# A change to a kernel

A Trainium2 kernel in raw Bass. Each change is traced through the code before it is run; then its result is given, and at the end why.

## The inputs

From the reference program:

~~~python
kernel_name = 'mk_cond_seq_d4_seqx_r4_44f69a'
~~~

The reference program's inputs, by name, type and shape:

~~~text
x: float32 [16, 256, 256]
cond_1024: float32 [16, 256]
L0_cond_wq: float32 [256, 256]
L0_cond_wk: float32 [64, 256]
L0_cond_wv: float32 [64, 256]
L0_cond_wo: float32 [256, 256]
L0_cond_w1: float32 [1024, 256]
L0_cond_b1: float32 [1024]
L0_cond_w2: float32 [256, 1024]
L0_cond_b2: float32 [256]
L0_cond_wc: float32 [1536, 256]
L0_cond_bc: float32 [1536]
L1_cond_Wqkv: float32 [256, 768]
L1_cond_Wproj: float32 [256, 256]
L1_cond_bproj: float32 [256]
L1_cond_W1: float32 [256, 1024]
L1_cond_b1: float32 [1024]
L1_cond_W2: float32 [1024, 256]
L1_cond_b2: float32 [256]
L1_cond_g1: float32 [256]
L1_cond_be1: float32 [256]
L1_cond_g2: float32 [256]
L1_cond_be2: float32 [256]
L1_cond_Wada: float32 [256, 1536]
L1_cond_bada: float32 [1536]
L2_cond_Wqkv: float32 [256, 768]
L2_cond_bqkv: float32 [768]
L2_cond_Wproj: float32 [256, 256]
L2_cond_bproj: float32 [256]
L2_cond_W1: float32 [256, 1024]
L2_cond_b1: float32 [1024]
L2_cond_W2: float32 [1024, 256]
L2_cond_b2: float32 [256]
L2_cond_Wt: float32 [256, 1536]
L2_cond_bt: float32 [1536]
L2_cond_g1: float32 [256]
L2_cond_be1: float32 [256]
L2_cond_g2: float32 [256]
L2_cond_be2: float32 [256]
L3_cond_g1: float32 [256]
L3_cond_g2: float32 [256]
L3_cond_w_qkv: float32 [256, 768]
L3_cond_b_qkv: float32 [768]
L3_cond_w_ao: float32 [256, 256]
L3_cond_b_ao: float32 [256]
L3_cond_w_fc: float32 [256, 2048]
L3_cond_b_fc: float32 [2048]
L3_cond_w_fo: float32 [1024, 256]
L3_cond_b_fo: float32 [256]
L3_cond_w_t1: float32 [256, 512]
L3_cond_b_t1: float32 [512]
L3_cond_w_t2: float32 [256, 1024]
L3_cond_b_t2: float32 [1024]
~~~

## The kernel

This version passes the check below. Parts that the changes do not touch are left out, as marked.

~~~python
import numpy as np
import concourse.bass as bass
from concourse import mybir
from contextlib import ExitStack
F32 = mybir.dt.float32
F32R = mybir.dt.float32r
BF16 = mybir.dt.bfloat16
ALU = mybir.AluOpType
ACT = mybir.ActivationFunctionType
AX = mybir.AxisListType
P = 128
NL = 4
NSEQ = 16
T = 256
D = 256
H = 16
HD = D // H
DFF = 1024
NT = T // P
KD = D // P
NJ = DFF // P
HB = H // 2
STK = 48
ROWS = 64
RING = 4
STACKED = 16 * 4
SCRATCHED = 16 * 6
PRING = 8
NTILE = NL * NSEQ
SCALE = HD ** -0.5
MASKED = -1.0e30
EPS = (1e-5, 1e-5, 1e-5, float(np.finfo(np.float32).eps))
CAUSAL, ROPE = 1, 3
QKV_BIAS = (False, False, True, True)
WQ_COLS = (3 * D, 3 * D, 3 * D, 5 * D)
W1_COLS = (DFF, DFF, DFF, 2 * DFF)
V_SC1, V_SH1, V_SC2, V_SH2, V_G1, V_BE1, V_G2, V_BE2, V_BQ, V_BK, V_BV, V_BQR, V_BKR = range(0, 26, 2)
V_B1 = 26
V_T1 = 42
NVEC = 46
C_S1, C_B1, C_S2, C_B2 = 0, 2, 4, 6
H2T_AT = 8
CHUNK = 1024
def build(nc, a, out):
    ctx = ExitStack()
    with ctx:
        def sb(name, shape, dt=F32):
            return ctx.enter_context(nc.sbuf_tensor(name, shape, dt))
        def sem(name):
            return ctx.enter_context(nc.semaphore(name))
        X = sb("X", [P, NSEQ, NT, D])
        IDENT = sb("IDENT", [P, P])
        IDENTB = sb("IDENTB", [P, P], BF16)
        MASK = sb("MASK", [P, 2, 2, T], BF16)
        ROT = sb("ROT", [P, 2, T])
        VEC = sb("VEC", [P, NL, NVEC])
        COND = sb("COND", [P, NL, 8, NSEQ])
        HALF = sb("HALF", [P, NT])
        WQ = [[sb(f"WQ{p}{x}", [P, KD, max(WQ_COLS[p::2])], F32R) for x in "hl"] for p in range(2)]
        WO = [sb(f"WO{x}", [P, KD, D], F32R) for x in "hl"]
        RAW = [sb(f"RAW{i}", [P, CHUNK // 2]) for i in range(2)]
        XQ = sb("XQ", [P, NT, D])
        TOK = sb("TOK", [P, NT, D])
        ST1, ST2 = sb("ST1", [P, NT, 6]), sb("ST2", [P, NT, 6])
        MV1, MV2 = sb("MV1", [P, NT, 2]), sb("MV2", [P, NT, 2])
        RS1, RS2 = sb("RS1", [P, NT]), sb("RS2", [P, NT])
        TV = sb("TV", [P, NT])
        HF = sb("HF", [P, KD, T])
        H1 = [sb(f"H1{x}", [P, KD, T], F32R) for x in "hl"]
        H2 = [sb(f"H2{x}", [P, KD, T], F32R) for x in "hl"]
        QHL = sb("QHL", [P, 2, KD, T], F32R)
        KHL = sb("KHL", [P, 2, KD, T], F32R)
        QS = sb("QS", [P, HB, T], F32R)
        KS = sb("KS", [P, HB, T], F32R)
        V = sb("V", [P, NT, H, 32])
        NEGM = sb("NEGM", [P, NT, H])
        MT = sb("MT", [H, T], F32R)
        PR = sb("PR", [P, PRING, NT, T])
        OR = sb("OR", [P, 4, T])
        RZ = sb("RZ", [P, NT, H])
        G = sb("G", [P, RING, T])
        GH = [sb(f"GH{x}", [P, RING, T], F32R) for x in "hl"]
        GA = sb("GA", [P, 2, D])
        GM = sb("GM", [P, 2, D])
        B = ctx.enter_context(nc.psum_tensor("B", [P, 8, 512], F32))
        def bank(n, parts=2):
            return B[:, n, :].rearrange("p (a b) -> p a b", a=parts)
        sp_x, sp_const, sp_cw, sp_gs = sem("sp_x"), sem("sp_const"), sem("sp_cw"), sem("sp_gs")
        sp_raw = [sem("sp_raw0"), sem("sp_raw1")]
        sp_ga, sp_gm, sp_scr, sp_stk, sp_mt, sp_out = (sem("sp_" + x) for x in ("ga", "gm", "scr", "stk", "mt", "out"))
        pe_h1, pe_q, pe_k, pe_v, pe_s, pe_mt, pe_st, pe_pv, pe_ot1, pe_ot2, pe_wo, pe_h2, pe_up, pe_dn = (
            sem("pe_" + x) for x in ("h1", "q", "k", "v", "s", "mt", "st", "pv", "ot1", "ot2", "wo", "h2", "up", "dn"))
        ac_h1, ac_v, ac_mt, ac_exp, ac_o, ac_ot, ac_h2, ac_g, ac_w = (
            sem("ac_" + x) for x in ("h1", "v", "mt", "exp", "o", "ot", "h2", "g", "w"))
        dv_st1, dv_mv1, dv_xn1, dv_st2, dv_mv2, dv_xn2, dv_h1, dv_h2, dv_qh, dv_q, dv_kh, dv_k = (
            sem("dv_" + x) for x in ("st1", "mv1", "xn1", "st2", "mv2", "xn2", "h1", "h2", "qh", "q", "kh", "k"))
        dv_max, dv_rz, dv_on, dv_ot, dv_wo, dv_dn, dv_gh, dv_g, dv_rot, dv_rot2 = (
            sem("dv_" + x) for x in ("max", "rz", "on", "ot", "wo", "dn", "gh", "g", "rot", "rot2"))
        po_t1, po_rs1, po_t2, po_rs2, po_h1, po_h2, po_gl, po_xb1, po_x1, po_xb2, po_x2, po_w, po_init = (
            sem("po_" + x) for x in ("t1", "rs1", "t2", "rs2", "h1", "h2", "gl", "xb1", "x1", "xb2", "x2", "w", "init"))
        pc, cc, vc = sem("pe_cond"), sem("ac_cond"), sem("dv_cond")
        dv_init = sem("dv_init")
        q_scr = nc.dram_tensor("q_scratch", [3, HD, HB, KD, T], F32, kind="Internal").ap()
        k_scr = nc.dram_tensor("k_scratch", [3, HD, HB, KD, T], F32, kind="Internal").ap()
        g_scr = nc.dram_tensor("gate_scratch", [NL - 1, NSEQ, 4, D], F32, kind="Internal").ap()
        with ExitStack() as early:
            def esb(name, shape, dt=F32):
                return early.enter_context(nc.sbuf_tensor(name, shape, dt))
            CW = [esb(f"CW{l}", [P, KD, 6 * D]) for l in range(3)]
            CT1 = X[:, 8:10, :, :].rearrange("p s t d -> p s (t d)")
            CT2 = X[:, 10:14, :, :].rearrange("p (k s) t d -> p k (s t d)", k=KD)
            CT = esb("CT", [P, KD, NSEQ])
            SC = esb("SC", [P, KD, NSEQ])
            SLU = esb("SLU", [P, KD, NSEQ])
            Z3 = esb("Z3", [P, KD, NSEQ])
            U = esb("U", [P, 2, NSEQ])
            U2 = esb("U2", [P, 2, NSEQ])
            flat = PR[:].rearrange("p a b c -> p (a b c)")
            GR = flat[0:NSEQ, 0:12 * D].rearrange("p (l r d) -> p l r d", l=NL - 1, r=4)
            RB = [flat[0:NSEQ, 12 * D:16 * D].rearrange("p (r d) -> p r d", r=4), OR[0:NSEQ], G[0:NSEQ]]
# ... lines 121 to 125 left out
            def _(sp):
                sp.dma_start(CT[:], a["c_t"]).then_inc(sp_cw, 16)
                for l in range(3):
                    sp.dma_start(CW[l][:], a[f"cw{l}"].rearrange("(k p) n -> p k n", p=P)).then_inc(sp_cw, 16)
                sp.dma_start(CT1, a["cw_t1"].rearrange("(k p) n -> p k n", p=P)).then_inc(sp_cw, 16)
                sp.dma_start(CT2, a["cw_t2"].rearrange("(k p) n -> p k n", p=P)).then_inc(sp_cw, 16)
                sp.dma_start(VEC[:], a["vec"]).then_inc(sp_cw, 16)
                for l in range(3):
                    sp.dma_start(RB[l], a["rows"][l].partition_broadcast(NSEQ)).then_inc(sp_cw, 16)
                sp.dma_start(IDENT[:], a["ident"]).then_inc(sp_const, 16)
                sp.dma_start(ROT[:], a["rot"]).then_inc(sp_const, 16)
                sp.dma_start(MASK[:], a["mask"]).then_inc(sp_const, 16)
                sp.dma_start(IDENTB[:], a["ident_b"]).then_inc(sp_const, 16)
                x_in = a["x"].rearrange("s (t p) d -> p s t d", p=P)
                sp.dma_start(X[:, 0:8], x_in[:, 0:8]).then_inc(sp_x, 16)
                sp.wait_ge(vc, 10)
                sp.dma_start(g_scr.rearrange("l s r d -> s l r d"), GR).then_inc(sp_gs, 16)
                sp.wait_ge(pc, 5)
                sp.dma_start(X[:, 8:16], x_in[:, 8:16]).then_inc(sp_x, 16)
                sp.wait_ge(sp_gs, 16)
                sp.wait_ge(sp_x, 32)
                sp.wait_ge(sp_const, 64)
            @block.gpsimd
            def _(po):
                nc.gpsimd.memset(HALF[:], -0.5).then_inc(po_init, 1)
                nc.gpsimd.memset(QS[:].bitcast(F32), 0.0).then_inc(po_init, 1)
                nc.gpsimd.memset(KS[:].bitcast(F32), 1.0).then_inc(po_init, 1)
                nc.gpsimd.memset(V[:], 0.0).then_inc(po_init, 1)
                po.wait_ge(po_init, 4)
                nc.gpsimd.memset(V[:, :, :, HD:HD + 1], 1.0).then_inc(po_init, 1)
                po.wait_ge(po_init, 5)
            @block.scalar
            def _(ac):
                ac.wait_ge(sp_cw, 10 * 16)
                nc.scalar.activation(SC[:], CT[:], ACT.Silu).then_inc(cc, 1)
                ac.wait_ge(pc, 1)
                for k in range(KD):
                    nc.scalar.activation(SLU[:, k, :], t1tile[:, KD + k, :], ACT.Silu,
                                         bias=VEC[:, ROPE, V_T1 + KD + k:V_T1 + KD + k + 1]).then_inc(cc, 1)
            @block.tensor
            def _(pe):
                pe.wait_ge(sp_cw, 10 * 16)
                for f in range(2 * KD):
                    for k in range(KD):
                        last = nc.tensor.matmul(t1tile[:, f, :], CT1[:, k, f * P:(f + 1) * P], CT[:, k, :],
                                                start=(k == 0), stop=(k == KD - 1))
                last.then_inc(pc, 1)
                pe.wait_ge(cc, 1)
                for l in range(3):
                    for r, c0 in enumerate((2 * D, 5 * D)):
                        for k in range(KD):
                            last = nc.tensor.matmul(bank(2 + l)[0:NSEQ, r, :], SC[:, k, :], CW[l][:, k, c0:c0 + D],
                                                    start=(k == 0), stop=(k == KD - 1))
                    last.then_inc(pc, 1)
                for l in range(NL):
                    if l == ROPE:
                        pe.wait_ge(vc, 4)
                    w, m = (CT2, Z3) if l == ROPE else (CW[l], SC)
                    for c, c0 in enumerate(starts[l]):
                        for f in range(KD):
                            for k in range(KD):
                                last = nc.tensor.matmul(ctile[:, 8 * l + 2 * c + f, :],
                                                        w[:, k, c0 + f * P:c0 + (f + 1) * P], m[:, k, :],
                                                        start=(k == 0), stop=(k == KD - 1))
                last.then_inc(pc, 1)
            @block.vector
            def _(dv):
                n = [0]
                def chain(ins):
                    n[0] += 1
                    ins.then_inc(dv_init, 1)
                def settle():
                    dv.wait_ge(dv_init, n[0])
                dv.wait_ge(sp_cw, 10 * 16)
                dv.wait_ge(cc, 3)
                for k in range(KD):
                    nc.vector.scalar_tensor_tensor(Z3[:, k, :], t1tile[:, k, :], VEC[:, ROPE, V_T1 + k:V_T1 + k + 1],
                                                   SLU[:, k, :], ALU.add, ALU.mult).then_inc(vc, 2)
                for l in range(3):
                    dv.wait_ge(pc, 2 + l)
                    for r in range(2):
                        chain(nc.vector.tensor_tensor(GR[:, l, 2 * r, :], bank(2 + l)[0:NSEQ, r, :],
                                                      RB[l][:, 2 * r, :], ALU.add))
                settle()
                for l in range(3):
                    for r in range(2):
                        nc.vector.tensor_tensor(GR[:, l, 2 * r + 1, :], GR[:, l, 2 * r, :], RB[l][:, 2 * r + 1, :],
                                                ALU.mult).then_inc(vc, 1)
                dv.wait_ge(pc, 5)
                for l in range(NL):
                    for half, (sc, sh, g, be, cs, cb) in enumerate(((V_SC1, V_SH1, V_G1, V_BE1, C_S1, C_B1),
                                                                   (V_SC2, V_SH2, V_G2, V_BE2, C_S2, C_B2))):
                        for f in range(KD):
                            def vec(c):
                                return VEC[:, l, c + f:c + f + 1]
                            tile = 8 * l + 4 * half + f
                            chain(nc.vector.tensor_scalar(U[:, f, :], ctile[:, tile, :], vec(sc), 1.0, ALU.add, ALU.add))
                            chain(nc.vector.tensor_scalar(U2[:, f, :], ctile[:, tile + KD, :], vec(sh), None, ALU.add))
                            settle()
                            chain(nc.vector.tensor_scalar(COND[:, l, cs + f, :], U[:, f, :], vec(g), None, ALU.mult))
                            chain(nc.vector.scalar_tensor_tensor(COND[:, l, cb + f, :], U[:, f, :], vec(be), U2[:, f, :],
                                                                 ALU.mult, ALU.add))
                            settle()
        W1 = [sb(f"W1{x}", [P, KD, 2 * DFF], F32R) for x in "hl"]
        W2 = [sb(f"W2{x}", [P, NJ, D], F32R) for x in "hl"]
        HC = CHUNK // 2
# ... lines 232 to 287 left out
        def seq(s):
            return slice(s, s + 1) if isinstance(s, int) else bass.ds(s, 1)
        def at_least(eng, s, value):
            if not isinstance(value, int) or value > 0:
                eng.wait_ge(s, value)
        def apart(eng):
            eng.nop(nofuse=True)
        def steps(eng, body):
            t = -2
            for l in range(NL):
                lo = NSEQ * l + 2 + (l in (0, ROPE))
                hi = NSEQ * l + NSEQ - 2
                while t < lo:
                    body(Step(t, None))
                    t += 1
                with eng.Fori(lo, hi) as i:
                    body(Step(i, l))
                t = hi
            while t < NTILE + 2:
                body(Step(t, None))
                t += 1
        block = ctx.enter_context(nc.Block())
        @block.tensor
        def _(pe):
# ... lines 312 to 315 left out
            def project(dst, w, x):
                for k in range(KD):
                    last = product(dst, [v[:, k] for v in w], [v[:, k] for v in x], k == 0, k == KD - 1)
                return last
            def cols(w, c):
                return [v[:, :, c:c + P] for v in w]
            def weights(l, what):
                pe.wait_ge(ac_w, done[l, what])
                pe.wait_ge(po_w, done[l, what])
            def body(s):
                def scores(h):
                    a_, b = s.a, ROWS * (h // HB)
                    if h == 0:
                        pe.wait_ge(sp_stk, STACKED * (a_ + 1))
                        at_least(pe, ac_exp, H * s.na)
                    elif h >= 2:
                        pe.wait_ge(dv_max, H * a_ + h - 1)
                    for i in range(NT):
                        dst = bank(4 + h % 2)[:, i, :]
                        last = nc.tensor.matmul(dst, QS[b:b + STK, h % HB, i * P:(i + 1) * P], KS[b:b + STK, h % HB, :],
                                                start=True, stop=(s.la != CAUSAL))
                        if s.la == CAUSAL:
                            last = nc.tensor.matmul(dst, IDENTB[:], MASK[:, 0, i, :], start=False, stop=True)
                    last.then_inc(pe_s, 1)
                def up(j):
                    m, dst = s.m, bank(3 - j % 2)
                    if j == 0:
                        weights(s.lm, "1")
                        pe.wait_ge(dv_h2, m + 1)
                        pe.wait_ge(po_h2, m + 1)
                        at_least(pe, dv_k, s.nq)
                    elif j == 1:
                        at_least(pe, dv_k, s.nq)
                        at_least(pe, ac_v, s.nq)
                    elif s.lm == ROPE:
                        pe.wait_ge(dv_g, NJ * (m - NSEQ * ROPE) + j - 1)
                    else:
                        pe.wait_ge(ac_g, NJ * m + j - 1)
                    last = project(dst[:, 0, :], cols(W1, j * P), H2)
                    if s.lm == ROPE:
                        last = project(dst[:, 1, :], cols(W1, DFF + j * P), H2)
                    last.then_inc(pe_up, 1)
                def down(j):
                    m = s.m
                    if j == 0:
                        weights(s.lm, "2")
                        at_least(pe, dv_wo, s.r_done)
                        at_least(pe, ac_o, 2 * s.na)
                    pe.wait_ge(dv_gh, NJ * m + j + 1)
                    pe.wait_ge(po_gl, NJ * m + j + 1)
                    for i in range(NT):
                        for n, (x, y) in enumerate(((0, 0), (0, 1), (1, 0))):
                            last = nc.tensor.matmul(bank(7)[:, i, :], GH[x][:, j % RING, i * P:(i + 1) * P],
                                                    W2[y][:, j, :], start=(j == 0 and n == 0 and i == 0),
                                                    stop=(j == NJ - 1 and n == 2), skip_group_check=True)
                    last.then_inc(pe_dn, 1)
                def to_features(dst, src):
                    for f in range(KD):
                        for i in range(NT):
                            last = nc.tensor.transpose(dst[:, f, i * P:(i + 1) * P], src[:, i, f * P:(f + 1) * P], IDENT[:])
                    return last
                def outputs_to_tokens():
                    pe.wait_ge(ac_o, 2 * s.r + 2)
                    at_least(pe, ac_h2, s.nr)
                    at_least(pe, dv_q, s.nq)
                    for i in range(NT):
                        for g in range(4):
                            last = nc.tensor.transpose(bank(i, 4)[:, g, :], OR[:, g, i * P:(i + 1) * P], IDENT[:])
                        last.then_inc(pe_ot1, 1)
                def outputs_to_features():
                    pe.wait_ge(dv_on, 2 * s.r + 2)
                    to_features(bank(6), TOK).then_inc(pe_ot2, 1)
                def output_projection():
                    weights(s.lr, "o")
                    pe.wait_ge(ac_ot, s.r + 1)
                    pe.wait_ge(dv_ot, s.r + 1)
                    for i in range(NT):
                        for k in range(KD):
                            last = product(bank(7)[:, i, :], [x[:, k, i * P:(i + 1) * P] for x in H1],
                                           [w[:, k, :] for w in WO], k == 0, k == KD - 1)
                    last.then_inc(pe_wo, 1)
                def norm_1():
                    pe.wait_ge(dv_xn1, s.q + 1)
                    at_least(pe, dv_q, s.nq)
                    at_least(pe, dv_on, 2 * s.r_done)
                    to_features(bank(1), XQ).then_inc(pe_h1, 1)
                def norm_2():
                    pe.wait_ge(dv_xn2, s.r + 1)
                    to_features(bank(0), TOK).then_inc(pe_h2, 1)
                for j in range(NJ):
                    if s.r is not None:
                        if j == 1:
                            outputs_to_tokens()
                        if j == 3:
                            outputs_to_features()
                        if j == 5:
                            output_projection()
                    if j == 6 and s.q is not None:
                        norm_1()
                    if s.m is not None:
                        up(j)
                        if j >= 6:
                            down(j - 6)
                for h in range(H):
                    if s.a is not None:
                        scores(h)
                    if h % 2 == 1 and h // 2 + 2 < NJ and s.m is not None:
                        down(h // 2 + 2)
                    if h == H2T_AT and s.r is not None:
                        norm_2()
                if s.q is not None:
                    wq, rope = WQ[s.lq % 2], s.lq == ROPE
                    weights(s.lq, "q")
                    pe.wait_ge(dv_h1, s.q + 1)
                    pe.wait_ge(po_h1, s.q + 1)
                    for f in range(KD):
                        last = project(bank(1)[:, f, :], cols(wq, f * P), H1)
                    if rope:
                        at_least(pe, ac_h2, s.r_done)
                        for f in range(KD):
                            last = project(bank(0)[:, f, :], cols(wq, 3 * D + f * P), H1)
                    last.then_inc(pe_q, 1)
                if s.a is not None:
                    pe.wait_ge(dv_max, H * s.a + H)
                    at_least(pe, ac_ot, s.r_done)
                    at_least(pe, dv_ot, s.r_done)
                    for i in range(NT):
                        last = nc.tensor.transpose(B[0:H, 6, i * P:(i + 1) * P], NEGM[:, i, :], IDENT[:])
                    last.then_inc(pe_mt, 1)
                if s.q is not None:
                    if s.m is not None:
                        if s.lm == ROPE:
                            pe.wait_ge(dv_g, NJ * (s.m - NSEQ * ROPE) + NJ)
                        else:
                            pe.wait_ge(ac_g, NJ * s.m + NJ)
                    at_least(pe, ac_v, s.nq)
                    at_least(pe, dv_k, s.nq)
                    for f in range(KD):
                        last = project(bank(3)[:, f, :], cols(wq, D + f * P), H1)
                    if rope:
                        for f in range(KD):
                            last = project(bank(2)[:, f, :], cols(wq, 4 * D + f * P), H1)
                    last.then_inc(pe_k, 1)
                def values():
                    if rope:
                        pe.wait_ge(dv_k, s.q + 1)
                    for i in range(NT):
                        for k in range(KD):
                            last = product(bank(2)[:, i, :], [x[:, k, i * P:(i + 1) * P] for x in H1],
                                           [w[:, k, 2 * D:3 * D] for w in wq], k == 0, k == KD - 1)
                    last.then_inc(pe_v, 1)
                if s.q is not None and (s.a is None or not rope):
                    values()
                if s.a is not None:
                    a_ = s.a
                    def outputs(g):
                        pe.wait_ge(ac_exp, H * a_ + 4 * g + 4)
                        if g == 0:
                            pe.wait_ge(ac_v, a_ + 1)
                            pe.wait_ge(ac_mt, a_ + 1)
                        if g == 2:
                            at_least(pe, dv_dn, s.m_done)
                        for k in range(NT):
                            for j in range(4):
                                h = 4 * g + j
                                last = nc.tensor.matmul(bank(6 + g // 2)[32 * j:32 * j + 32, g % 2, :],
                                                        V[:, k, h, :], PR[:, h % PRING, k, :],
                                                        start=(k == 0), stop=(k == NT - 1))
                        last.then_inc(pe_pv, 1)
                    pe.wait_ge(sp_mt, 32 * (a_ + 1))
                    for h in range(H):
                        b = ROWS * (h // HB)
                        if h >= 2:
                            pe.wait_ge(ac_exp, H * a_ + h - 1)
                        for k in range(NT):
                            dst = bank(4 + h % 2)[:, k, :]
                            last = nc.tensor.matmul(dst, KS[b:b + ROWS, h % HB, k * P:(k + 1) * P],
                                                    QS[b:b + ROWS, h % HB, :], start=True, stop=(s.la != CAUSAL))
                            if s.la == CAUSAL:
                                last = nc.tensor.matmul(dst, IDENTB[:], MASK[:, 1, k, :], start=False, stop=True)
                        last.then_inc(pe_st, 1)
                        if h % 4 == 2 and h > 4:
                            outputs(h // 4 - 1)
                        if h == HB and s.q is not None and rope:
                            values()
                    outputs(3)
            steps(pe, body)
        @block.scalar
        def _(ac):
            def split_hi(l, what):
                for n in range(first[l, what], done[l, what]):
                    ac.wait_ge(sp_raw[n % 2], 16 * (n // 2 + 1))
                    nc.scalar.activation(order[n][1][0], raw_view(n), ACT.Copy).then_inc(ac_w, 1)
            def cond(s, layer, sequence, c):
                return COND[:, layer, c, seq(sequence)]
            def body(s):
                if s.m is None:
                    if s.r is not None:
                        outputs_hi(s)
                    modulate(s, s.q, s.lq, s.sq, 0)
                for j in range(NJ) if s.m is not None else ():
                    m = s.m
                    ac.wait_ge(pe_up, NJ * m + j + 1)
                    if j == 0:
                        at_least(ac, dv_k, s.nq)
                    at_least(ac, dv_gh, NJ * m + j + 1 - RING)
                    at_least(ac, po_gl, NJ * m + j + 1 - RING)
                    if s.lm == ROPE:
                        nc.scalar.activation(G[:, j % RING, :], bank(3 - j % 2)[:, 1, :], ACT.Silu,
                                             bias=VEC[:, ROPE, V_B1 + NJ + j:V_B1 + NJ + j + 1]).then_inc(ac_g, 1)
                    else:
                        nc.scalar.activation(G[:, j % RING, :], bank(3 - j % 2)[:, 0, :], ACT.Gelu,
                                             bias=VEC[:, s.lm, V_B1 + j:V_B1 + j + 1]).then_inc(ac_g, 1)
                    if j == 2 and s.r is not None:
                        outputs_hi(s)
                    if j == 5:
                        modulate(s, s.q, s.lq, s.sq, 0)
                modulate(s, s.r, s.lr, s.sr, 1)
                if s.a is not None:
                    a_ = s.a
                    ac.wait_ge(pe_mt, a_ + 1)
                    at_least(ac, sp_mt, 32 * s.na)
                    nc.scalar.activation(MT[:], B[0:H, 6, 0:T], ACT.Copy).then_inc(ac_mt, 1)
                    for h in range(H):
                        ac.wait_ge(pe_st, H * a_ + h + 1)
                        at_least(ac, pe_pv, 4 * a_ + h // 4 - 1)
                        nc.scalar.activation(PR[:, h % PRING, :, :], bank(4 + h % 2), ACT.Exp, scale=SCALE).then_inc(ac_exp, 1)
                        if h == 12:
                            evacuate(s, 0)
                    evacuate(s, 1)
                if s.q is not None:
                    ac.wait_ge(pe_v, s.q + 1)
                    at_least(ac, pe_pv, 4 * s.a_done)
                    nc.scalar.activation(V[:, :, :, 0:HD], B[:, 2, :].rearrange("p (i h d) -> p i h d", i=NT, h=H),
                                         ACT.Copy).then_inc(ac_v, 1)
                if s.conv_q is not None:
                    split_hi(s.conv_q, "q")
                if s.conv_o is not None:
                    split_hi(s.conv_o, "o")
                if s.conv_12 is not None:
                    split_hi(s.conv_12, "1")
                    split_hi(s.conv_12, "2")
            def outputs_hi(s):
                ac.wait_ge(pe_ot2, s.r + 1)
                at_least(ac, pe_v, s.nq)
                for f in range(KD):
                    if QKV_BIAS[s.lr]:
                        last = nc.scalar.activation(H1[0][:, f, :], bank(6)[:, f, :], ACT.Identity,
                                                    bias=VEC[:, s.lr, V_BV + f:V_BV + f + 1])
                    else:
                        last = nc.scalar.activation(H1[0][:, f, :], bank(6)[:, f, :], ACT.Copy)
                last.then_inc(ac_ot, 1)
            def evacuate(s, half):
                ac.wait_ge(pe_pv, 4 * s.a + 2 * half + 2)
                at_least(ac, pe_ot1, 2 * s.r_done)
                nc.scalar.activation(OR[:, 2 * half:2 * half + 2, :], bank(6 + half), ACT.Copy).then_inc(ac_o, 1)
            def modulate(s, tile, layer, sequence, second):
                if tile is None:
                    return
                if second:
                    nbank, sc, sh, s_pe, s_ac = 0, C_S2, C_B2, pe_h2, ac_h2
                    at_least(ac, dv_h1, s.q_done)
                    at_least(ac, po_h1, s.q_done)
                else:
                    nbank, sc, sh, s_pe, s_ac = 1, C_S1, C_B1, pe_h1, ac_h1
                    at_least(ac, dv_h2, s.nr)
                    at_least(ac, po_h2, s.nr)
                ac.wait_ge(s_pe, tile + 1)
                for f in range(KD):
                    last = nc.scalar.activation(HF[:, f, :], bank(nbank)[:, f, :], ACT.Identity,
                                                bias=cond(s, layer, sequence, sh + f), scale=cond(s, layer, sequence, sc + f))
                last.then_inc(s_ac, 1)
            steps(ac, body)
        @block.vector
        def _(dv):
            def statistics(x, st, mv, s_st, s_mv, n):
                for i in range(NT):
                    last = nc.vector.bn_stats(st[:, i, :], x[i])
                last.then_inc(s_st, 1)
                dv.wait_ge(s_st, n + 1)
                apart(dv)
                for i in range(NT):
                    last = nc.vector.bn_aggr(mv[:, i, :], st[:, i, :])
                last.then_inc(s_mv, 1)
            def normalise(dst, x, mv, rs, s_xn, rms):
                for i in range(NT):
                    if rms:
                        last = nc.vector.tensor_scalar(dst[:, i, :], x[i], rs[:, i:i + 1], None, ALU.mult)
                    else:
                        last = nc.vector.tensor_scalar(dst[:, i, :], x[i], mv[:, i, 0:1], rs[:, i:i + 1],
                                                       ALU.subtract, ALU.mult)
                last.then_inc(s_xn, 1)
            def tokens(sequence):
                return [X[:, seq(sequence), i, :] for i in range(NT)]
            def body(s):
                def maximum(h):
                    a_ = s.a
                    dv.wait_ge(pe_s, H * a_ + h + 1)
                    if h == 0:
                        at_least(dv, pe_mt, s.na)
                    nc.vector.tensor_reduce(NEGM[:, :, h], bank(4 + h % 2), op=ALU.max, axis=AX.X,
                                            negate=True).then_inc(dv_max, 1)
                def hidden(j):
                    m = s.m
                    dv.wait_ge(ac_g, NJ * m + j + 1)
                    if s.lm == ROPE:
                        nc.vector.scalar_tensor_tensor(G[:, j % RING, :], bank(3 - j % 2)[:, 0, :],
                                                       VEC[:, ROPE, V_B1 + j:V_B1 + j + 1], G[:, j % RING, :],
                                                       ALU.add, ALU.mult).then_inc(dv_g, 1)
                        dv.wait_ge(dv_g, NJ * (m - NSEQ * ROPE) + j + 1)
                    at_least(dv, pe_dn, NJ * m + j + 1 - RING)
                    nc.vector.tensor_copy(GH[0][:, j % RING, :], G[:, j % RING, :]).then_inc(dv_gh, 1)
                def split_1():
                    if s.q is None:
                        return
                    dv.wait_ge(ac_h1, s.q + 1)
                    at_least(dv, pe_v, s.nq)
                    at_least(dv, pe_wo, s.r_done)
                    nc.vector.tensor_copy(H1[0][:], HF[:]).then_inc(dv_h1, 1)
                def normalised_outputs():
                    at_least(dv, po_x2, s.nm)
                    for i in range(NT):
                        dv.wait_ge(pe_ot1, 2 * s.r + i + 1)
                        heads = B[:, i, :].rearrange("p (h c) -> p h c", h=H)
                        nc.vector.reciprocal(RZ[:, i, :], heads[:, :, HD]).then_inc(dv_rz, 1)
                        dv.wait_ge(dv_rz, 2 * s.r + i + 1)
                        nc.vector.tensor_tensor(TOK[:, i, :].rearrange("p (h d) -> p h d", h=H), heads[:, :, 0:HD],
                                                RZ[:, i, :].unsqueeze(2).to_broadcast([P, H, HD]),
                                                ALU.mult).then_inc(dv_on, 1)
                def outputs_lo():
                    dv.wait_ge(ac_ot, s.r + 1)
                    if QKV_BIAS[s.lr]:
                        for f in range(KD):
                            last = nc.vector.scalar_tensor_tensor(H1[1][:, f, :], bank(6)[:, f, :],
                                                                  VEC[:, s.lr, V_BV + f:V_BV + f + 1],
                                                                  H1[0][:, f, :].bitcast(F32), ALU.add, ALU.subtract)
                    else:
                        last = nc.vector.tensor_tensor(H1[1][:], bank(6), H1[0][:].bitcast(F32), ALU.subtract)
                    last.then_inc(dv_ot, 1)
                if s.r is not None:
                    normalised_outputs()
                for j in range(NJ):
                    if s.m is not None and j < 6:
                        hidden(j)
                    if s.r is not None:
                        if j == 0:
                            outputs_lo()
                        if j == 2:
                            dv.wait_ge(pe_wo, s.r + 1)
                            multiply(s, bank(7), GA, sp_ga, s.r, s.lr).then_inc(dv_wo, 1)
                split_1()
                for h in range(H):
                    if s.a is not None:
                        maximum(h)
                    if s.m is not None and h in (0, 1):
                        hidden(6 + h)
                    if s.r is not None:
                        if h == 1:
                            dv.wait_ge(po_x1, s.r + 1)
                            statistics(tokens(s.sr), ST2, MV2, dv_st2, dv_mv2, s.r)
                        if h == 5:
                            dv.wait_ge(po_rs2, s.r + 1)
                            normalise(TOK, tokens(s.sr), MV2, RS2, dv_xn2, s.lr == ROPE)
                        if h == 12:
                            dv.wait_ge(ac_h2, s.r + 1)
                            at_least(dv, pe_up, NJ * s.m_done)
                            nc.vector.tensor_copy(H2[0][:], HF[:]).then_inc(dv_h2, 1)
                if s.m is not None:
                    dv.wait_ge(pe_dn, NJ * s.m + NJ)
                    at_least(dv, pe_h2, s.r_done)
                    multiply(s, bank(7), GM, sp_gm, s.m, s.lm).then_inc(dv_dn, 1)
                if s.q is not None:
                    split_qk(s, pe_q, QHL, 1, 0, V_BQ, V_BQR, dv_qh, dv_q, 0)
                    split_qk(s, pe_k, KHL, 3, 2, V_BK, V_BKR, dv_kh, dv_k, 1)
                if s.n is not None:
                    if s.ln > 0:
                        dv.wait_ge(po_x2, s.n - (NSEQ - 1))
                    statistics(tokens(s.sn), ST1, MV1, dv_st1, dv_mv1, s.n)
                    dv.wait_ge(po_rs1, s.n + 1)
                    at_least(dv, pe_h1, s.q_done)
                    normalise(XQ, tokens(s.sn), MV1, RS1, dv_xn1, s.ln == ROPE)
            def multiply(s, src, rows, s_rows, n, layer):
                if layer == ROPE:
                    return nc.vector.tensor_copy(TOK[:], src)
                dv.wait_ge(s_rows, 16 * (n + 1))
                return nc.vector.tensor_tensor(TOK[:], src, rows[:, 0:1, :].to_broadcast([P, NT, D]), ALU.mult)
            def split_qk(s, s_pe, dst, nbank, nswap, vb, vbr, s_hi, s_lo, which):
                dv.wait_ge(s_pe, s.q + 1)
                at_least(dv, sp_scr, SCRATCHED * s.nq)
                if s.lq == ROPE:
                    if s.m is not None:
                        dv.wait_ge(po_gl, NJ * s.m_done)
                    if which == 1:
                        dv.wait_ge(dv_q, s.q + 1)
                    r = s.q - NSEQ * ROPE
                    for c, nb, b in ((0, nbank, vb), (1, nswap, vbr)):
                        for f in range(KD):
                            last = nc.vector.scalar_tensor_tensor(G[:, 2 * c + f, :], bank(nb)[:, f, :],
                                                                  VEC[:, ROPE, b + f:b + f + 1], ROT[:, c, :],
                                                                  ALU.add, ALU.mult)
                    last.then_inc(dv_rot, 1)
                    dv.wait_ge(dv_rot, 2 * r + which + 1)
                    nc.vector.tensor_tensor(G[:, 0:2, :], G[:, 0:2, :], G[:, 2:4, :], ALU.add).then_inc(dv_rot2, 1)
                    dv.wait_ge(dv_rot2, 2 * r + which + 1)
                    nc.vector.tensor_copy(dst[:, 0], G[:, 0:2, :]).then_inc(s_hi, 1)
                    dv.wait_ge(s_hi, s.q + 1)
                    nc.vector.tensor_tensor(dst[:, 1], G[:, 0:2, :], dst[:, 0].bitcast(F32), ALU.subtract).then_inc(s_lo, 1)
                elif QKV_BIAS[s.lq]:
                    for f in range(KD):
                        last = nc.vector.tensor_scalar(dst[:, 0, f, :], bank(nbank)[:, f, :],
                                                       VEC[:, s.lq, vb + f:vb + f + 1], None, ALU.add)
                    last.then_inc(s_hi, 1)
                    dv.wait_ge(s_hi, s.q + 1)
                    for f in range(KD):
                        last = nc.vector.scalar_tensor_tensor(dst[:, 1, f, :], bank(nbank)[:, f, :],
                                                              VEC[:, s.lq, vb + f:vb + f + 1],
                                                              dst[:, 0, f, :].bitcast(F32), ALU.add, ALU.subtract)
                    last.then_inc(s_lo, 1)
                else:
                    nc.vector.tensor_copy(dst[:, 0], bank(nbank)).then_inc(s_hi, 1)
                    dv.wait_ge(s_hi, s.q + 1)
                    nc.vector.tensor_tensor(dst[:, 1], bank(nbank), dst[:, 0].bitcast(F32), ALU.subtract).then_inc(s_lo, 1)
            steps(dv, body)
        @block.gpsimd
        def _(po):
# ... lines 741 to 745 left out
            def rstd(mv, rs, s_mv, s_t, s_rs, n, layer):
                po.wait_ge(s_mv, n + 1)
                if layer == ROPE:
                    nc.gpsimd.tensor_tensor(TV[:], mv[:, :, 0], mv[:, :, 0], ALU.mult).then_inc(s_t, 1)
                    po.wait_ge(s_t, n + 2 * (n - NSEQ * ROPE) + 1)
                    nc.gpsimd.tensor_tensor(TV[:], TV[:], mv[:, :, 1], ALU.add).then_inc(s_t, 1)
                    po.wait_ge(s_t, n + 2 * (n - NSEQ * ROPE) + 2)
                    apart(po)
                    nc.gpsimd.tensor_scalar(TV[:], TV[:], EPS[layer], None, ALU.add).then_inc(s_t, 1)
                    po.wait_ge(s_t, n + 2 * (n - NSEQ * ROPE) + 3)
                else:
                    apart(po)
# ... lines 758 to 764 left out
            def residual_1(s):
# ... lines 766 to 772 left out
                apart(po)
                nc.gpsimd.tensor_tensor(x, x, TOK[:], ALU.add).then_inc(po_x1, 1)
            def body(s):
                for j in range(NJ):
                    if s.m is not None:
                        po.wait_ge(dv_gh, NJ * s.m + j + 1)
                        nc.gpsimd.tensor_tensor(GH[1][:, j % RING, :], G[:, j % RING, :], GH[0][:, j % RING, :].bitcast(F32),
                                                ALU.subtract).then_inc(po_gl, 1)
# ... lines 781 to 784 left out
                if s.r is not None:
                    rstd(MV2, RS2, dv_mv2, po_t2, po_rs2, s.r, s.lr)
                    po.wait_ge(ac_h2, s.r + 1)
                    po.wait_ge(dv_h2, s.r + 1)
                    nc.gpsimd.tensor_tensor(H2[1][:], HF[:], H2[0][:].bitcast(F32), ALU.subtract).then_inc(po_h2, 1)
                if s.m is not None:
                    m, xm = s.m, x_of(s.sm)
                    po.wait_ge(dv_xn2, m + 1)
                    po.wait_ge(sp_gm, 16 * (m + 1))
                    apart(po)
# ... lines 795 to 797 left out
                    apart(po)
                    nc.gpsimd.tensor_tensor(xm, xm, TOK[:], ALU.add).then_inc(po_x2, 1)
                if s.n is not None:
                    rstd(MV1, RS1, dv_mv1, po_t1, po_rs1, s.n, s.ln)
# ... lines 802 to 808 left out
            def low_1(s):
                if s.q is None:
                    return
                po.wait_ge(dv_h1, s.q + 1)
                nc.gpsimd.tensor_tensor(H1[1][:], HF[:], H1[0][:].bitcast(F32), ALU.subtract).then_inc(po_h1, 1)
            steps(po, body)
        @block.sync
        def _(sp):
            def hold(s, value):
                at_least(sp, s, value)
                apart(sp)
            def load_raw(l, what):
                for n in range(first[l, what], done[l, what]):
                    if n >= 2:
                        hold(po_w, n - 1)
                    sp.dma_start(raw_view(n), order[n][0]).then_inc(sp_raw[n % 2], 16)
            def rows(dst, layer, sequence, half):
                if layer == ROPE:
                    return dst[:], a["rows_last"][half].partition_broadcast(P)
                src = g_scr[layer, seq(sequence), 2 * half:2 * half + 2, :].rearrange("a r d -> (a r) d")
                return dst[:], src.partition_broadcast(P)
            def store(s, tile, sequence):
                hold(po_x2, tile + 1)
                o = out[seq(sequence), :, :].rearrange("a (t p) d -> p (a t) d", p=P)
                sp.dma_start(o, X[:, seq(sequence), :, :].rearrange("p a t d -> p (a t) d")).then_inc(sp_out, 16)
            def body(s):
                if s.r is not None:
                    hold(dv_wo, s.nr)
                    hold(po_xb1, s.nr)
                    sp.dma_start(*rows(GA, s.lr, s.sr, 0)).then_inc(sp_ga, 16)
                if s.m is not None:
                    hold(dv_dn, s.nm)
                    hold(po_xb2, s.nm)
                    sp.dma_start(*rows(GM, s.lm, s.sm, 1)).then_inc(sp_gm, 16)
                    if s.lm == ROPE and not (isinstance(s.m, int) and s.m == NSEQ * ROPE):
                        store(s, s.m - 1, s.sm - 1)
                if s.a is not None:
                    hold(ac_mt, s.a + 1)
                    for half in range(2):
                        row = ROWS * half + STK
                        sp.dma_start(QS[row:row + 1, :, :].bitcast(F32),
                                     MT[HB * half:HB * half + HB, :].bitcast(F32)).then_inc(sp_mt, 16)
                if s.q is not None:
                    hold(sp_stk, STACKED * s.nq)
                    for s_dv, src, scr, ranks in ((dv_q, QHL, q_scr, (0, 1, 0)), (dv_k, KHL, k_scr, (0, 0, 1))):
                        hold(s_dv, s.q + 1)
                        for r, x in enumerate(ranks):
                            sp.dma_start(scr[r].rearrange("d h f n -> h d (f n)"),
                                         src[:, x].rearrange("p f n -> p (f n)").bitcast(F32)).then_inc(sp_scr, 16)
                    hold(sp_scr, SCRATCHED * (s.q + 1))
                    hold(pe_st, H * s.a_done)
                    for scr, dst in ((q_scr, QS), (k_scr, KS)):
                        for half in range(2):
                            b = ROWS * half
                            sp.dma_start(dst[b:b + STK, :, :].bitcast(F32),
                                         scr[:, :, :, half, :].rearrange("r d h n -> (r d) h n")).then_inc(sp_stk, 16)
                if s.conv_q is not None:
                    load_raw(s.conv_q, "q")
                if s.conv_o is not None:
                    load_raw(s.conv_o, "o")
                if s.conv_12 is not None:
                    load_raw(s.conv_12, "1")
                    load_raw(s.conv_12, "2")
            steps(sp, body)
            store(None, NTILE - 1, NSEQ - 1)
            sp.wait_ge(sp_out, 16 * NSEQ)
def lay_out(i):
    g = {k: np.asarray(v) for k, v in i.items()}
    d = {"x": g["x"]}
    def cols(v):
        return np.asarray(v).reshape(-1, P).T
# ... lines 880 to 883 left out
    def spread(w):
        return np.repeat(w.T.reshape(D, 4, 1, HD), rep, axis=2).reshape(D, D)
# ... lines 886 to 911 left out
    for l, bq in ((2, g["L2_cond_bqkv"]), (3, g["L3_cond_b_qkv"])):
        for c, v in zip((V_BQ, V_BK, V_BV), bq.reshape(3, D)):
            put(l, c, v)
    put(3, V_BQR, g["L3_cond_b_qkv"][0:D][swap])
    put(3, V_BKR, g["L3_cond_b_qkv"][D:2 * D][swap])
    for l, v in enumerate((g["L0_cond_b1"], g["L1_cond_b1"], g["L2_cond_b1"], g["L3_cond_b_fc"])):
        put(l, V_B1, v)
# ... lines 919 to 937 left out
def kernel(**inputs):
# ... lines 939 to 942 left out
    aps = {k[3:]: nc.dram_tensor(k, v.shape, mybir.dt.from_np(v.dtype), kind="ExternalInput").ap() for k, v in arrays.items()}
    out = nc.dram_tensor("out", (NSEQ, T, D), F32, kind="ExternalOutput").ap()
# ... lines 945 to 947 left out
~~~

## The check

Each version is built for the chip and then run in the instruction-level simulator with its race detector on. The run must end, and the outputs must be finite and agree with the reference within bounds. A version can fail by a data race, a semaphore race, a deadlock, NaN or inf, wrong values, a read of memory that it has not written, or a refusal by the build. The simulator fills memory that was never written with NaN and refuses most reads of bytes that still belong to an earlier tile.

## Change 1, to the kernel above

~~~diff
--- before.py
+++ after.py
@@ -39,7 +39,8 @@
 V_T1 = 42
 NVEC = 46
 C_S1, C_B1, C_S2, C_B2 = 0, 2, 4, 6
-H2T_AT = 8
+NORM2_AT, VALUES_AT = 5, 8
+SCORES_AT = 4
 CHUNK = 1024
 def build(nc, a, out):
     ctx = ExitStack()
@@ -400,29 +401,37 @@
                     at_least(pe, dv_on, 2 * s.r_done)
                     to_features(bank(1), XQ).then_inc(pe_h1, 1)
                 def norm_2():
+                    at_least(pe, dv_q, s.q_done)
                     pe.wait_ge(dv_xn2, s.r + 1)
                     to_features(bank(0), TOK).then_inc(pe_h2, 1)
-                for j in range(NJ):
+                def early_scores(upto):
+                    while s.a is not None and at[0] < upto:
+                        scores(at[0])
+                        at[0] += 1
+                at = [0]
+                for j in range(NJ + 2):
                     if s.r is not None:
                         if j == 1:
                             outputs_to_tokens()
-                        if j == 3:
+                        if j == 2:
                             outputs_to_features()
-                        if j == 5:
+                        if j == 4:
                             output_projection()
-                    if j == 6 and s.q is not None:
+                    if j == 5 and s.q is not None:
                         norm_1()
                     if s.m is not None:
-                        up(j)
-                        if j >= 6:
-                            down(j - 6)
-                for h in range(H):
-                    if s.a is not None:
-                        scores(h)
-                    if h % 2 == 1 and h // 2 + 2 < NJ and s.m is not None:
-                        down(h // 2 + 2)
-                    if h == H2T_AT and s.r is not None:
-                        norm_2()
+                        if j < NJ:
+                            up(j)
+                            if j >= SCORES_AT:
+                                early_scores(at[0] + 1)
+                        if j >= 5:
+                            down(j - 5)
+                            early_scores(at[0] + 1)
+                for j in range(5, NJ):
+                    if s.m is not None:
+                        down(j)
+                    early_scores(at[0] + 2)
+                early_scores(H)
                 if s.q is not None:
                     wq, rope = WQ[s.lq % 2], s.lq == ROPE
                     weights(s.lq, "q")
@@ -431,7 +440,7 @@
                     for f in range(KD):
                         last = project(bank(1)[:, f, :], cols(wq, f * P), H1)
                     if rope:
-                        at_least(pe, ac_h2, s.r_done)
+                        at_least(pe, ac_h2, s.nr)
                         for f in range(KD):
                             last = project(bank(0)[:, f, :], cols(wq, 3 * D + f * P), H1)
                     last.then_inc(pe_q, 1)
@@ -496,9 +505,13 @@
                         last.then_inc(pe_st, 1)
                         if h % 4 == 2 and h > 4:
                             outputs(h // 4 - 1)
-                        if h == HB and s.q is not None and rope:
+                        if h == VALUES_AT and s.q is not None and rope:
                             values()
+                        if h == NORM2_AT and s.r is not None:
+                            norm_2()
                     outputs(3)
+                elif s.r is not None:
+                    norm_2()
             steps(pe, body)
         @block.scalar
         def _(ac):
@@ -530,7 +543,8 @@
                         outputs_hi(s)
                     if j == 5:
                         modulate(s, s.q, s.lq, s.sq, 0)
-                modulate(s, s.r, s.lr, s.sr, 1)
+                if s.a is None:
+                    modulate(s, s.r, s.lr, s.sr, 1)
                 if s.a is not None:
                     a_ = s.a
                     ac.wait_ge(pe_mt, a_ + 1)
@@ -540,6 +554,8 @@
                         ac.wait_ge(pe_st, H * a_ + h + 1)
                         at_least(ac, pe_pv, 4 * a_ + h // 4 - 1)
                         nc.scalar.activation(PR[:, h % PRING, :, :], bank(4 + h % 2), ACT.Exp, scale=SCALE).then_inc(ac_exp, 1)
+                        if h == NORM2_AT + 2:
+                            modulate(s, s.r, s.lr, s.sr, 1)
                         if h == 12:
                             evacuate(s, 0)
                     evacuate(s, 1)
@@ -654,39 +670,43 @@
                     last.then_inc(dv_ot, 1)
                 if s.r is not None:
                     normalised_outputs()
+                at = [0]
+                def early_maxima(upto):
+                    while s.a is not None and at[0] < upto:
+                        maximum(at[0])
+                        at[0] += 1
                 for j in range(NJ):
-                    if s.m is not None and j < 6:
+                    if s.m is not None:
                         hidden(j)
+                        if j >= 5:
+                            early_maxima(at[0] + 1 + (j > 5))
                     if s.r is not None:
                         if j == 0:
                             outputs_lo()
-                        if j == 2:
+                        if j == 3:
                             dv.wait_ge(pe_wo, s.r + 1)
                             multiply(s, bank(7), GA, sp_ga, s.r, s.lr).then_inc(dv_wo, 1)
-                split_1()
-                for h in range(H):
-                    if s.a is not None:
-                        maximum(h)
-                    if s.m is not None and h in (0, 1):
-                        hidden(6 + h)
-                    if s.r is not None:
-                        if h == 1:
-                            dv.wait_ge(po_x1, s.r + 1)
-                            statistics(tokens(s.sr), ST2, MV2, dv_st2, dv_mv2, s.r)
-                        if h == 5:
-                            dv.wait_ge(po_rs2, s.r + 1)
-                            normalise(TOK, tokens(s.sr), MV2, RS2, dv_xn2, s.lr == ROPE)
-                        if h == 12:
-                            dv.wait_ge(ac_h2, s.r + 1)
-                            at_least(dv, pe_up, NJ * s.m_done)
-                            nc.vector.tensor_copy(H2[0][:], HF[:]).then_inc(dv_h2, 1)
+                    if j == 4:
+                        split_1()
+                early_maxima(H)
+                if s.r is not None:
+                    dv.wait_ge(po_x1, s.r + 1)
+                    statistics(tokens(s.sr), ST2, MV2, dv_st2, dv_mv2, s.r)
+                if s.q is not None:
+                    split_qk(s, pe_q, QHL, 1, 0, V_BQ, V_BQR, dv_qh, dv_q, 0)
+                if s.r is not None:
+                    dv.wait_ge(po_rs2, s.r + 1)
+                    normalise(TOK, tokens(s.sr), MV2, RS2, dv_xn2, s.lr == ROPE)
+                if s.q is not None:
+                    split_qk(s, pe_k, KHL, 3, 2, V_BK, V_BKR, dv_kh, dv_k, 1)
+                if s.r is not None:
+                    dv.wait_ge(ac_h2, s.r + 1)
+                    at_least(dv, pe_up, NJ * s.m_done)
+                    nc.vector.tensor_copy(H2[0][:], HF[:]).then_inc(dv_h2, 1)
                 if s.m is not None:
                     dv.wait_ge(pe_dn, NJ * s.m + NJ)
                     at_least(dv, pe_h2, s.r_done)
                     multiply(s, bank(7), GM, sp_gm, s.m, s.lm).then_inc(dv_dn, 1)
-                if s.q is not None:
-                    split_qk(s, pe_q, QHL, 1, 0, V_BQ, V_BQR, dv_qh, dv_q, 0)
-                    split_qk(s, pe_k, KHL, 3, 2, V_BK, V_BKR, dv_kh, dv_k, 1)
                 if s.n is not None:
                     if s.ln > 0:
                         dv.wait_ge(po_x2, s.n - (NSEQ - 1))
@@ -856,9 +876,10 @@
                             sp.dma_start(scr[r].rearrange("d h f n -> h d (f n)"),
                                          src[:, x].rearrange("p f n -> p (f n)").bitcast(F32)).then_inc(sp_scr, 16)
                     hold(sp_scr, SCRATCHED * (s.q + 1))
-                    hold(pe_st, H * s.a_done)
-                    for scr, dst in ((q_scr, QS), (k_scr, KS)):
-                        for half in range(2):
+                    for half in range(2):
+                        if s.a is not None:
+                            hold(pe_st, H * s.a + HB * (half + 1))
+                        for scr, dst in ((q_scr, QS), (k_scr, KS)):
                             b = ROWS * half
                             sp.dma_start(dst[b:b + STK, :, :].bitcast(F32),
                                          scr[:, :, :, half, :].rearrange("r d h n -> (r d) h n")).then_inc(sp_stk, 16)
~~~

### Trace

1. Hunks in order.
   - Constants: `H2T_AT` goes; `NORM2_AT, VALUES_AT = 5, 8` and `SCORES_AT = 4` come.
   - PE front: `norm_2` gains a `dv_q` wait. The `j` loop runs to `NJ + 2`, downs start at `j >= 5`, and scores (banks 4 and 5, `pe_s`, `dv_max`) are interleaved with `up` (banks 3 and 2) and `down` (bank 7, `pe_dn`). The output steps move to j 2 and 4, and `norm_1` to 5.
   - PE q projection: the bank 0 wait becomes `s.nr`.
   - PE second pass: `values` at h 8, `norm_2` (bank 0, `pe_h2`) at h 5, or alone when there is no `a`.
   - ACT: the second `modulate` (HF, `ac_h2`) moves after the exp of h 7.
   - DVE: `hidden` runs for all j, with maxima (NEGM, `dv_max`) from j 5. The GA multiply is at j 3 and `split_1` at j 4. Statistics, `split_qk`, `normalise` and the H2 copy are reordered.
   - SP: the QS/KS reload is split into halves on `pe_st`.

2. `Step` is left out. The loop bounds `lo = NSEQ * l + 2 + ...` and `hi = NSEQ * l + NSEQ - 2` fit n, q, a, r, m = t+2, t+1, t, t-1, t-2. On that reading t = 2 is the first step with both `s.m` (0) and `s.a` (2). The argument below needs only a step where both are present, which the steady `Fori` body is too.

3. SP halves. Half 0 reloads rows 0..47 of QS and KS after `hold(pe_st, H * s.a + HB)`. The second pass reads `KS[b:b + ROWS, ...]` with b = 0 only for h 0..7, and the scores of all heads precede it on PE. The Trainium skill's page on the tensor engine states that matmuls start and complete in program order, so the eighth `pe_st` covers these reads. Half 1 waits for 16a + 16. The next `scores(0)` still waits for the full `STACKED * (a_ + 1)`. Closed.

4. Does moving `norm_2` let bank 0 collide? In a ROPE step the q projection writes bank 0, and `split_qk` reads it before `dv_q`. The new `at_least(pe, dv_q, s.q_done)` orders `norm_2` after that read. The projection's `ac_h2 >= s.nr` covers the previous tile's modulate. Closed.

5. Does the late `modulate` close a cycle with `norm_2`? PE reaches `norm_2` after the second-pass matmuls of h 5. It needs `dv_xn2` and `dv_q`, which DVE gives after the statistics and the q split. The q split needs `pe_q`, issued earlier. ACT modulates after exp 7, needing `pe_st` of h 7 and `pe_h2`, both issued before `outputs(2)`. `outputs(2)` at h 14 needs `dv_dn`, which follows the H2 copy (on `ac_h2`) and `pe_h2`. Exp 8 needs `pe_pv` of `outputs(0)`, issued at h 6. No cycle. The ROPE `values` at h 8 needs `dv_k`, which precedes the wait on `ac_h2` in DVE order. Closed. `rstd` and `residual_1` are partly left out; the printed waits show nothing against it.

6. Downs: j 5..9 give `down(0)`..`down(4)`, the second loop gives 5..7, eight in all. `down(0)` waits for `dv_wo >= s.r_done`. DVE raises it at j 3 on `pe_wo`, issued at PE j 4 ahead of `up(4)`. No cycle there.

7. Interleaved scores at t = 2 (m = 0, a = 2). PE by hand, with `at[0] = 0`:
   - j 4: output projection, `up(4)`, then `early_scores(1)` gives `scores(0)`, with no `dv_max` wait.
   - j 5: `norm_1`, `up(5)`, then `scores(1)`, again with no `dv_max` wait. Then `down(0)`, taking `pe_dn` to 1. Then `early_scores(at[0] + 1)` gives `scores(2)`.
   - `scores(2)` executes `pe.wait_ge(dv_max, H * a_ + h - 1)`, that is 32 + 2 - 1 = 33.
   - j 6: `up(6)`, `scores(3)`, and only then `down(1)`.

8. Who brings `dv_max` to 33? Earlier tiles with a = 0 and 1 leave it at 32. `maximum(0)` of this step is the next increment. DVE calls it from `early_maxima(at[0] + 1 + (j > 5))`, first at j 5, and the line before that is `hidden(j)`. So `maximum(0)` follows `hidden(5)`.

9. What does `hidden(5)` need?
   - `dv.wait_ge(ac_g, NJ * m + j + 1)` asks for 6. `up(5)` is issued, and ACT's j 5 needs `dv_gh` and `po_gl` at 2, so this can be met.
   - `at_least(dv, pe_dn, NJ * m + j + 1 - RING)` asks for 0 + 5 + 1 - 4 = 2. `down` increments `pe_dn` once per call, so 2 needs `down(1)`.
   - `hidden(4)` asks for `pe_dn` 1, which `down(0)` gives. DVE therefore really reaches the wait for 2.

10. Can `down(1)` run anyway? It sits at PE j 6, after the queued `scores(2)`, whose wait is an explicit one on PE. PE waits for `dv_max` 33 before `down(1)`; DVE waits for `pe_dn` 2 before `maximum(0)`. No other printed line raises `dv_max` or `pe_dn`, so the cycle is closed and independent of timing. In the old order, `down(0)` and `down(1)` both stood ahead of every score, which kept this wait satisfiable.

11. Does the general step behave the same? With any m and a, the thresholds are 8m + 2 against a value of 8m + 1, and 16a + 1 against 16a. The cycle recurs in every step with both stages.

12. Is something met earlier, at t < 2? There `s.m` is None, so PE issues no `up` or `down`. Scores come from the second loop and `early_scores(H)`, while DVE reaches `early_maxima(H)` after `multiply` on `pe_wo`. PE issued that projection before the scores. `split_1` waits for `ac_h1`, which ACT gives before the exps, and PE issues `norm_1` before any score. At t = 1, `TOK` is normalised behind `po_x1` and `po_rs2`, and HF is rewritten behind `dv_h1` and `po_h1`. No race is visible in the printed lines.

13. Weighing. The half-wise reload and the moved `norm_2` are held by their waits. The certain fault is the two-engine cycle at the first step holding both an MLP tile and an attention tile: PE in `scores(2)`, DVE in `hidden(5)`. The forecast is a deadlock there.

Verdict before the run: it deadlocks (chance of passing: 3 in 100).

### Result

The version deadlocked.

~~~text
DeadlockException: Deadlock detected!
simulate(): machine quiescent with 30 timeline(s) still parked — deadlock:
  core 0 I-12425: parked on SemWait { wait: SyncWait { sync_type: semaphore, id: 125, ant_name: Some("pe_dn"), wait_mode: sem_ge_imm, wait_value: Some(2), wait_reg: None }, receive_overhead_ns: 7 }
  core 0 I-15493: parked on SemWait { wait: SyncWait { sync_type: semaphore, id: 153, ant_name: Some("dv_gh"), wait_mode: sem_ge_imm, wait_value: Some(6), wait_reg: None }, receive_overhead_ns: 35 }
  core 0 I-16974: parked on SemWait { wait: SyncWait { sync_type: semaphore, id: 128, ant_name: Some("ac_mt"), wait_mode: sem_ge_imm, wait_value: Some(3), wait_reg: None }, receive_overhead_ns: 0 }
  core 0 I-874: parked on SemWait { wait: SyncWait { sync_type: semaphore, id: 147, ant_name: Some("dv_max"), wait_mode: sem_ge_imm, wait_value: Some(33), wait_reg: None }, receive_overhead_ns: 29 }
[cut]
~~~

## Trying a fix

Step 10 found it: PE's `scores(2)` is parked on `dv_max` 33, DVE's `hidden(5)` on `pe_dn` 2. Pool's `dv_gh` 6 and SP's `ac_mt` 3 follow; the list is cut. Maxima 0-1, 0-3 and 0-4 must precede `hidden(5)`, `hidden(6)` and `hidden(7)`.

~~~diff
--- before.py
+++ after.py
@@ -679,6 +679,6 @@
                     if s.m is not None:
                         hidden(j)
-                        if j >= 5:
-                            early_maxima(at[0] + 1 + (j > 5))
+                        if j >= SCORES_AT:
+                            early_maxima(at[0] + 2)
                     if s.r is not None:
                         if j == 0:
~~~

Two, four and six maxima now precede `hidden(5)`, `hidden(6)` and `hidden(7)`, so PE reaches `down(1)`, `down(2)` and `down(3)`. `maximum(1)` needs `up(5)`, `maximum(3)` `up(6)`, `maximum(5)` `up(7)`; in a ROPE step these need `dv_g` only from `hidden(3)`, `hidden(4)` and `hidden(5)`, already issued. Two maxima now precede `split_1`; Pool's left-out lines likely tolerate that. A later fault that the deadlock hid remains the main risk. Chance of passing: 82 in 100.

The patched version passed the check.

The pass confirms that the cycle is cured in this version; it was not run on a chip. The call order changes and no wait is dropped. `maximum(5)` before `hidden(7)` is one more than needed, and `hidden(5)` and `split_1` give up starting ahead of the first two maxima. The alternative place is PE's order of downs and scores. The left-out Pool lines were a guess. No hunk was tested alone.

## Why change 1 failed

The deciding rule comes from the code: each engine runs its own stream in order, and an explicit wait holds everything behind it. Before the change, `hidden(6)` followed `maximum(0)` and `hidden(7)` followed `maximum(1)`, while `down(2)` stood behind `scores(1)`, which has no `dv_max` wait, and `down(3)` behind `scores(2)` and `scores(3)`, which ask for maxima 0 and 1 only, so the ring waits could be met. A chip would hang too: the Trainium skill's page on debugging hangs lists an unsatisfiable set of semaphore waits as a cause.

The trace in hindsight. Steps 7 to 10 decided it, and they hold. Step 2 inferred the tile offsets because `Step` is left out; the thresholds in the message agree with m = 0 and a = 2. Step 5 rested partly on the left-out `rstd` and `residual_1`. The failing run stopped before it could test steps 3 to 5 in such a step; the patched version keeps the split reload and the moved `norm_2`, and passed with them. The trace named no second fault, and none showed. It worked the order out for `hidden(5)` only, though `hidden(6)` and `hidden(7)` needed maxima ahead of them as well. Step 11's recurrence at later steps was not run.

To carry over. When score and down-projection work is interleaved on one engine, write both engines' call orders side by side with the ring threshold (j + 1 - RING), and check for every j, not just the first that blocks, that each awaited increment stands ahead of any wait that depends on it.
